# Rotation of the PSUM banks that hold the hidden layer of the feed-forward stage

A Trainium2 kernel in raw Bass, reviewed for correctness before it was run.

## The reference

~~~python
import numpy as np
import jax
import jax.numpy as jnp
def _softmax(x, axis=-1):
    return jax.nn.softmax(x, axis=axis)
def _gelu(x):
    return jax.nn.gelu(x, approximate=True)
def _silu(x):
    return jax.nn.silu(x)
def _sigmoid(x):
    return jax.nn.sigmoid(x)
def _layernorm(x, axis=-1, eps=1e-05):
    m = jnp.mean(x, axis=axis, keepdims=True)
    v = jnp.var(x, axis=axis, keepdims=True)
    return (x - m) / jnp.sqrt(v + eps)
def _scatter_add(tgt, idx, src, axis=0):
    return tgt.at[idx].add(src)
def _segment_sum(src, seg, n):
    return jax.ops.segment_sum(src, seg, n)
kernel_name = 'mk_pixart_seq_d1_seqx_r4_915f68'
def setup_inputs(seed: int=0):
    np.random.seed(seed)
    _w = jnp.asarray
    def _rec_inputs():
        import jax
        import jax.numpy as jnp
        _rk = jax.random.key(seed)
        x = -0.0005207 + 1.001 * jax.random.normal(jax.random.fold_in(_rk, 1), (4, 512, 256), jnp.float32)
        _lenS = 512 - jax.random.randint(jax.random.fold_in(_rk, 7), (4,), 0, max(1, 512 // 4) + 1, jnp.int32)
        _lenS2 = 512 - jax.random.randint(jax.random.fold_in(_rk, 8), (4,), 0, max(1, 512 // 4) + 1, jnp.int32)
        cond_1024 = 0.000887014 + 1.03683 * jax.random.normal(jax.random.fold_in(_rk, 11), (4, 256), jnp.float32)
        _ctx_768P = jax.random.normal(jax.random.fold_in(_rk, 12), (4, 16, 192), jnp.float32)
        _ctx_768c = jax.random.dirichlet(jax.random.fold_in(_rk, 512), 0.3 * jnp.ones((16,), jnp.float32), (4, 512))
        _ctx_768t = jnp.einsum('bsk,bkd->bsd', _ctx_768c, _ctx_768P)
        _ctx_768t = _ctx_768t * jax.lax.rsqrt(jnp.mean(jnp.square(_ctx_768t)) + 1e-12) * 0.953939
        ctx_768 = 0.000599585 + 1.00006 * (_ctx_768t + 0.3 * jax.random.normal(jax.random.fold_in(_rk, 612), (4, 512, 192), jnp.float32))
        return (x, cond_1024, ctx_768)
    x, cond_1024, ctx_768 = _rec_inputs()
    def _L0_xcond_setup():
        import jax, jax.numpy as jnp
        import numpy as np
        B, N, M = (2, 256, 128)
        D, H, DH = (256, 16, 64)
        MID = H * DH
        DC = 192
        MULT = 4
        EPS = 1e-05
        def _ln(x, w, b):
            mu = jnp.mean(x, -1, keepdims=True)
            var = jnp.mean((x - mu) ** 2, -1, keepdims=True)
            return (x - mu) * jax.lax.rsqrt(var + EPS) * w + b
        def _sincos(n, d):
            inv = 1.0 / 10000.0 ** (jnp.arange(0, d, 2, dtype=jnp.float32) / d)
            ang = jnp.arange(n, dtype=jnp.float32)[:, None] * inv[None, :]
            return (jnp.sin(ang), jnp.cos(ang))
        def _rope(x, sin, cos):
            s = sin[None, None]
            c = cos[None, None]
            xe = x[..., ::2]
            xo = x[..., 1::2]
            re = xe * c - xo * s
            ro = xe * s + xo * c
            return jnp.stack((re, ro), axis=-1).reshape(x.shape)
        def _heads(t):
            b, n, _ = t.shape
            return t.reshape(b, n, H, DH).transpose(0, 2, 1, 3)
        def _attn(xq, ctx, wq, wkv, wo, bo):
            q = _heads(xq @ wq)
            k, v = jnp.split(ctx @ wkv, 2, axis=-1)
            k = _heads(k)
            v = _heads(v)
            sq, cq = _sincos(q.shape[2], DH)
            sk, ck = _sincos(k.shape[2], DH)
            q = _rope(q, sq, cq)
            k = _rope(k, sk, ck)
            sim = jnp.einsum('bhnd,bhmd->bhnm', q, k) * DH ** (-0.5)
            a = jax.nn.softmax(sim, axis=-1)
            o = jnp.einsum('bhnm,bhmd->bhnd', a, v)
            o = o.transpose(0, 2, 1, 3).reshape(xq.shape[0], xq.shape[1], MID)
            return o @ wo + bo
        def _adaln(x, c, lw, lb, gw, gb, bw, bb):
            g = (c @ gw + gb)[:, None, :]
            bt = (c @ bw + bb)[:, None, :]
            return _ln(x, lw, lb) * (1.0 + g) + bt
        ks = jax.random.split(jax.random.key(seed), 24)
        s = 0.02
        inp = {'x': jax.random.normal(ks[0], (B, N, D), jnp.float32), 'cond': jax.random.normal(ks[1], (B, D), jnp.float32), 'context': jax.random.normal(ks[2], (B, M, DC), jnp.float32), 'ln1_w': jnp.ones((D,), jnp.float32), 'ln1_b': jnp.zeros((D,), jnp.float32), 'g1_w': jax.random.normal(ks[3], (D, D), jnp.float32) * s, 'g1_b': jnp.zeros((D,), jnp.float32), 'b1_w': jax.random.normal(ks[4], (D, D), jnp.float32) * s, 'b1_b': jnp.zeros((D,), jnp.float32), 'ln2_w': jnp.ones((D,), jnp.float32), 'ln2_b': jnp.zeros((D,), jnp.float32), 'g2_w': jax.random.normal(ks[5], (D, D), jnp.float32) * s, 'g2_b': jnp.zeros((D,), jnp.float32), 'b2_w': jax.random.normal(ks[6], (D, D), jnp.float32) * s, 'b2_b': jnp.zeros((D,), jnp.float32), 'sa_wq': jax.random.normal(ks[7], (D, MID), jnp.float32) * s, 'sa_wkv': jax.random.normal(ks[8], (D, 2 * MID), jnp.float32) * s, 'sa_wo': jax.random.normal(ks[9], (MID, D), jnp.float32) * s, 'sa_bo': jnp.zeros((D,), jnp.float32), 'ca_lnc_w': jnp.ones((DC,), jnp.float32), 'ca_lnc_b': jnp.zeros((DC,), jnp.float32), 'ca_wq': jax.random.normal(ks[10], (D, MID), jnp.float32) * s, 'ca_wkv': jax.random.normal(ks[11], (DC, 2 * MID), jnp.float32) * s, 'ca_wo': jax.random.normal(ks[12], (MID, D), jnp.float32) * s, 'ca_bo': jnp.zeros((D,), jnp.float32), 'ff_w1': jax.random.normal(ks[13], (D, MULT * D), jnp.float32) * s, 'ff_b1': jnp.zeros((MULT * D,), jnp.float32), 'ff_w2': jax.random.normal(ks[14], (MULT * D, D), jnp.float32) * s, 'ff_b2': jnp.zeros((D,), jnp.float32)}
        return inp
    _L0_xcond_all = _L0_xcond_setup()
    _L0_xcond_in = {k: v for k, v in _L0_xcond_all.items() if k in ('ln1_w', 'ln1_b', 'g1_w', 'g1_b', 'b1_w', 'b1_b', 'ln2_w', 'ln2_b', 'g2_w', 'g2_b', 'b2_w', 'b2_b', 'sa_wq', 'sa_wkv', 'sa_wo', 'sa_bo', 'ca_lnc_w', 'ca_lnc_b', 'ca_wq', 'ca_wkv', 'ca_wo', 'ca_bo', 'ff_w1', 'ff_b1', 'ff_w2', 'ff_b2')}
    del _L0_xcond_all
    return {'x': x, 'cond_1024': cond_1024, 'ctx_768': ctx_768, 'L0_xcond_ln1_w': _L0_xcond_in['ln1_w'], 'L0_xcond_ln1_b': _L0_xcond_in['ln1_b'], 'L0_xcond_g1_w': _L0_xcond_in['g1_w'], 'L0_xcond_g1_b': _L0_xcond_in['g1_b'], 'L0_xcond_b1_w': _L0_xcond_in['b1_w'], 'L0_xcond_b1_b': _L0_xcond_in['b1_b'], 'L0_xcond_ln2_w': _L0_xcond_in['ln2_w'], 'L0_xcond_ln2_b': _L0_xcond_in['ln2_b'], 'L0_xcond_g2_w': _L0_xcond_in['g2_w'], 'L0_xcond_g2_b': _L0_xcond_in['g2_b'], 'L0_xcond_b2_w': _L0_xcond_in['b2_w'], 'L0_xcond_b2_b': _L0_xcond_in['b2_b'], 'L0_xcond_sa_wq': _L0_xcond_in['sa_wq'], 'L0_xcond_sa_wkv': _L0_xcond_in['sa_wkv'], 'L0_xcond_sa_wo': _L0_xcond_in['sa_wo'], 'L0_xcond_sa_bo': _L0_xcond_in['sa_bo'], 'L0_xcond_ca_lnc_w': _L0_xcond_in['ca_lnc_w'], 'L0_xcond_ca_lnc_b': _L0_xcond_in['ca_lnc_b'], 'L0_xcond_ca_wq': _L0_xcond_in['ca_wq'], 'L0_xcond_ca_wkv': _L0_xcond_in['ca_wkv'], 'L0_xcond_ca_wo': _L0_xcond_in['ca_wo'], 'L0_xcond_ca_bo': _L0_xcond_in['ca_bo'], 'L0_xcond_ff_w1': _L0_xcond_in['ff_w1'], 'L0_xcond_ff_b1': _L0_xcond_in['ff_b1'], 'L0_xcond_ff_w2': _L0_xcond_in['ff_w2'], 'L0_xcond_ff_b2': _L0_xcond_in['ff_b2']}
def reference(x, cond_1024, ctx_768, L0_xcond_ln1_w, L0_xcond_ln1_b, L0_xcond_g1_w, L0_xcond_g1_b, L0_xcond_b1_w, L0_xcond_b1_b, L0_xcond_ln2_w, L0_xcond_ln2_b, L0_xcond_g2_w, L0_xcond_g2_b, L0_xcond_b2_w, L0_xcond_b2_b, L0_xcond_sa_wq, L0_xcond_sa_wkv, L0_xcond_sa_wo, L0_xcond_sa_bo, L0_xcond_ca_lnc_w, L0_xcond_ca_lnc_b, L0_xcond_ca_wq, L0_xcond_ca_wkv, L0_xcond_ca_wo, L0_xcond_ca_bo, L0_xcond_ff_w1, L0_xcond_ff_b1, L0_xcond_ff_w2, L0_xcond_ff_b2):
    import jax
    import jax.numpy as jnp
    def _L0_xcond_ref(x, cond, context, ln1_w, ln1_b, g1_w, g1_b, b1_w, b1_b, ln2_w, ln2_b, g2_w, g2_b, b2_w, b2_b, sa_wq, sa_wkv, sa_wo, sa_bo, ca_lnc_w, ca_lnc_b, ca_wq, ca_wkv, ca_wo, ca_bo, ff_w1, ff_b1, ff_w2, ff_b2):
        import jax, jax.numpy as jnp
        import numpy as np
        B, N, M = (2, 256, 128)
        D, H, DH = (256, 16, 64)
        MID = H * DH
        DC = 192
        MULT = 4
        EPS = 1e-05
        def _ln(x, w, b):
            mu = jnp.mean(x, -1, keepdims=True)
            var = jnp.mean((x - mu) ** 2, -1, keepdims=True)
            return (x - mu) * jax.lax.rsqrt(var + EPS) * w + b
        def _sincos(n, d):
            inv = 1.0 / 10000.0 ** (jnp.arange(0, d, 2, dtype=jnp.float32) / d)
            ang = jnp.arange(n, dtype=jnp.float32)[:, None] * inv[None, :]
            return (jnp.sin(ang), jnp.cos(ang))
        def _rope(x, sin, cos):
            s = sin[None, None]
            c = cos[None, None]
            xe = x[..., ::2]
            xo = x[..., 1::2]
            re = xe * c - xo * s
            ro = xe * s + xo * c
            return jnp.stack((re, ro), axis=-1).reshape(x.shape)
        def _heads(t):
            b, n, _ = t.shape
            return t.reshape(b, n, H, DH).transpose(0, 2, 1, 3)
        def _attn(xq, ctx, wq, wkv, wo, bo):
            q = _heads(xq @ wq)
            k, v = jnp.split(ctx @ wkv, 2, axis=-1)
            k = _heads(k)
            v = _heads(v)
            sq, cq = _sincos(q.shape[2], DH)
            sk, ck = _sincos(k.shape[2], DH)
            q = _rope(q, sq, cq)
            k = _rope(k, sk, ck)
            sim = jnp.einsum('bhnd,bhmd->bhnm', q, k) * DH ** (-0.5)
            a = jax.nn.softmax(sim, axis=-1)
            o = jnp.einsum('bhnm,bhmd->bhnd', a, v)
            o = o.transpose(0, 2, 1, 3).reshape(xq.shape[0], xq.shape[1], MID)
            return o @ wo + bo
        def _adaln(x, c, lw, lb, gw, gb, bw, bb):
            g = (c @ gw + gb)[:, None, :]
            bt = (c @ bw + bb)[:, None, :]
            return _ln(x, lw, lb) * (1.0 + g) + bt
        attn_in = _adaln(x, cond, ln1_w, ln1_b, g1_w, g1_b, b1_w, b1_b)
        x = _attn(attn_in, attn_in, sa_wq, sa_wkv, sa_wo, sa_bo) + x
        cross_in = _adaln(x, cond, ln1_w, ln1_b, g1_w, g1_b, b1_w, b1_b)
        ctx_n = _ln(context, ca_lnc_w, ca_lnc_b)
        x = _attn(cross_in, ctx_n, ca_wq, ca_wkv, ca_wo, ca_bo) + x
        ffn_in = _adaln(x, cond, ln2_w, ln2_b, g2_w, g2_b, b2_w, b2_b)
        h = jax.nn.gelu(ffn_in @ ff_w1 + ff_b1, approximate=False)
        x = h @ ff_w2 + ff_b2 + x
        return x
    x = _L0_xcond_ref(x, cond_1024, ctx_768, L0_xcond_ln1_w, L0_xcond_ln1_b, L0_xcond_g1_w, L0_xcond_g1_b, L0_xcond_b1_w, L0_xcond_b1_b, L0_xcond_ln2_w, L0_xcond_ln2_b, L0_xcond_g2_w, L0_xcond_g2_b, L0_xcond_b2_w, L0_xcond_b2_b, L0_xcond_sa_wq, L0_xcond_sa_wkv, L0_xcond_sa_wo, L0_xcond_sa_bo, L0_xcond_ca_lnc_w, L0_xcond_ca_lnc_b, L0_xcond_ca_wq, L0_xcond_ca_wkv, L0_xcond_ca_wo, L0_xcond_ca_bo, L0_xcond_ff_w1, L0_xcond_ff_b1, L0_xcond_ff_w2, L0_xcond_ff_b2)
    return x
_drawn_inputs = setup_inputs
def setup_inputs(seed=0):
    import zlib
    import numpy as np
    out = dict(_drawn_inputs(seed))
    spreads = {'L0_xcond_ln1_w': (1.0, 0.6),
     'L0_xcond_ln1_b': (0.0, 0.384),
     'L0_xcond_g1_b': (0.0, 0.8),
     'L0_xcond_b1_b': (0.0, 0.358),
     'L0_xcond_ln2_w': (1.0, 0.6),
     'L0_xcond_ln2_b': (0.0, 0.618),
     'L0_xcond_g2_b': (0.0, 0.693),
     'L0_xcond_b2_b': (0.0, 0.764),
     'L0_xcond_sa_bo': (0.0, 0.1),
     'L0_xcond_ca_lnc_w': (1.0, 0.6),
     'L0_xcond_ca_lnc_b': (0.0, 0.531),
     'L0_xcond_ca_bo': (0.0, 0.1),
     'L0_xcond_ff_b1': (0.0, 0.271),
     'L0_xcond_ff_b2': (0.0, 0.1)}
    factors = {'L0_xcond_g1_w': 7.83, 'L0_xcond_sa_wq': 8.0, 'L0_xcond_ca_wq': 8.0}
    for name, (base, spread) in spreads.items():
        noise = np.random.default_rng([zlib.crc32(name.encode()), seed]).standard_normal(out[name].shape)
        drawn = base * np.exp(spread * noise) if base else spread * noise
        out[name] = jnp.asarray(drawn.astype(out[name].dtype))
    for name, factor in factors.items():
        out[name] = (out[name] * factor).astype(out[name].dtype)
    return out
~~~

## The kernel before

This version passed the check below.

Parts that the change does not touch are left out, as marked.

~~~python
import concourse.bass as bass
from concourse import mybir
from contextlib import ExitStack
F32 = mybir.dt.float32
F32R = mybir.dt.float32r
ALU = mybir.AluOpType
ACT = mybir.ActivationFunctionType
AX = mybir.AxisListType
NB = 4
N = 512
TT = N // 128
D = 256
KT = D // 128
DC = 192
CK = DC // KT
DH = 64
H = 16
NP = H // 2
FF = 4 * D
FT = FF // 128
EPS = 1e-5
QKV = 3 * 128
WQKV = KT * QKV
WPACK = WQKV + D
PAIRS = 2 * NP * NB
QUADS = PAIRS // 2
FIRST = -4
JOBS = 2 * QUADS
SCALE = DH ** -0.5
LOADS = (5, 7)
def build(nc, x_d, ctx_d, pack_d, cond_d, ada_d, cols_d, ctxln_d, rows_d, w1_d, w2_d, rope_d, out_d):
    stack = ExitStack()
    with stack:
        attention_only = ExitStack()
        def sb(name, shape, dt=F32, where=stack):
            return where.enter_context(nc.sbuf_tensor(name, shape, dt))
        def sem(name):
            return stack.enter_context(nc.semaphore(name))
# ... lines 39 to 82 left out
        attention_only.close()
        w1_hi = sb("w1_hi", [128, KT, FF], F32R)
        w1_lo = sb("w1_lo", [128, KT, FF], F32R)
        w2_hi = sb("w2_hi", [128, FT, D], F32R)
        w2_lo = sb("w2_lo", [128, FT, D], F32R)
        w1_raw = sb("w1_raw", [128, KT, FF])
        w2_raw = sb("w2_raw", [128, FT, D])
        hid = sb("hid", [128, 4, N])
        hid_hi = sb("hid_hi", [128, 4, N], F32R)
        hid_lo = sb("hid_lo", [128, 4, N], F32R)
# ... lines 93 to 97 left out
        ps = stack.enter_context(nc.psum_tensor("ps", [128, 8, N], F32))
        def sum_ps(g):
            return ps[:, 6 if g == PAIRS - 1 else 0, :]
        av_ps = ps[:, 1, :]
        job_ps = (ps[:, 3, :], ps[:, 4, :])
        side_ps = (ps[:, 5, :], ps[:, 6, :])
        last_ps = (ps[:, 7, :], ps[:, 6, :])
        def ln_ps(n, r):
            return ps[:, (6 if n >= LAST - 1 else 1, 7)[r], :]
        def score_ps(i):
            return ps[:, 2 * (i % 2):2 * (i % 2) + 2, :]
        def peak_ps(i):
            return ps[:, 4 + 2 * (i % 2):6 + 2 * (i % 2), :]
        ada_in = sem("ada_in")
        ada2_in = sem("ada2_in")
# ... lines 113 to 171 left out
        X, C = 0, 1
# ... lines 173 to 176 left out
        LAST = len(order) - 1
# ... lines 178 to 191 left out
        STATS = 2 * TT + 1
        STEPS = 6
        ADA_STEPS = 4 * KT
# ... lines 195 to 373 left out
        def _(act):
            act.preload_act_table_set("natural_log_exp_and_others")
            act.dma_start(cond[:, :, :], cond_d).then_inc(ada_in, 16)
            act.dma_start(ada_w[:, 0:2, :, :], ada_d[:, 0:2]).then_inc(ada_in, 16)
            act.dma_start(cols[:, :], cols_d).then_inc(cols_in, 16)
            act.dma_start(rope_rows[:, 0, :, :], rope_d[:, 0, :, 2, 0:32]).then_inc(rope_in, 16)
            act.dma_start(rope_rows[:, 1, :, :], rope_d[:, 1, :, 2, 32:64]).then_inc(rope_in, 16)
            act.dma_start(ada_w[:, 2:4, :, :], ada_d[:, 2:4]).then_inc(ada2_in, 16)
            act.dma_start(ctx_ln[:, :, :], ctxln_d).then_inc(cols_in, 16)
            act.dma_start(bias_rows[:, :, :], rows_d.partition_broadcast(128)).then_inc(rows_in, 16)
            def guess_rstd(n):
                act.wait_ge(ln_step, STATS * (n + 1))
                act.activation(rstd[:, :], var_eps[:, :], ACT.Ln).then_inc(ln_guess, 1)
                act.wait_ge(ln_guess, 2 * n + 1)
                act.activation(rstd[:, :], rstd[:, :], ACT.Exp, scale=-0.5).then_inc(ln_guess, 1)
            def norm_rows(n):
                src, rows = source(n)
                act.wait_ge(ln_newton, STEPS * (n + 1))
                if n > 0:
                    act.wait_ge(ln_split, 2 * n)
                for tt in range(TT):
                    act.activation(z[:, tt, 0:KT * rows], src[:, tt, :], ACT.Identity, bias=centre[:, tt:tt + 1],
                                   scale=rstd[:, tt:tt + 1]).then_inc(ln_rows, 1)
            def norm(n, r):
                kind, b, ada = order[n]
                rows = source(n)[1]
                act.wait_ge(ln_turned, 2 * n + 2)
                if kind == X:
                    scale, shift = ada_scale[:, ada, r, b:b + 1], ada_shift[:, ada, r, b:b + 1]
                else:
                    scale, shift = ctx_ln[:, 0, r:r + 1], ctx_ln[:, 1, r:r + 1]
                high = (xn_hi if kind == X else ctx_hi)[0:rows, b, r, :]
                turned_rows = ln_ps(n, r)[0:rows, :]
                act.activation(y[0:rows, r, :], turned_rows, ACT.Identity, bias=shift, scale=scale)
                act.activation(high, turned_rows, ACT.Identity, bias=shift, scale=scale).then_inc(ln_scaled, 1)
            def split_weights(w, m):
                act.wait_ge(w_loaded, loads_until(w))
                if w > 0:
                    last = NB * w - 1
                    if m == 0:
                        act.wait_ge(projected, 4 * last + 2)
                    elif m == 1:
                        act.wait_ge(projected, 4 * last + 4)
                    elif m == 2:
                        act.wait_ge(v_projected, 2 * last + 2)
                    else:
                        act.wait_ge(o_projected, 2 * last + 2)
                if m < 2:
                    for kt in range(KT):
                        c = slice(kt * D, (kt + 1) * D)
                        copied = act.copy(w_hi[:, m, c].rearrange("p (e a f) -> p e a f", e=2, a=4),
                                          w_raw[:, m, c].rearrange("p (a e f) -> p e a f", e=2, a=4))
                    copied.then_inc(w_high, 1)
                else:
                    act.copy(w_hi[:, m, :], w_raw[:, m, :]).then_inc(w_high, 1)
            def exp(g, i):
                act.wait_ge(scored, 4 * g + i + 1)
                if g > 0:
                    act.wait_ge(averaged, 4 * (g - 1) + i + 1)
                    act.wait_ge(added, 3 * (g - 1) + max(i, 1))
                act.activation(probs[:, i, :, :], score_ps(i), ACT.Exp, scale=SCALE).then_inc(exped, 1)
            def guess_inverse(g):
                act.wait_ge(summed, g + 1)
                if g > 0:
                    act.wait_ge(inverted, g)
                act.activation(inv[:, :], sum_ps(g), ACT.Ln).then_inc(logged, 1)
                act.wait_ge(logged, g + 1)
                act.activation(inv[:, :], inv[:, :], ACT.Exp, scale=-1.0).then_inc(guessed, 1)
            def high_qk(g):
                act.wait_ge(landed, 128 * (2 * (g // 2) + 2))
                if g >= 2:
                    act.wait_ge(scored, 4 * (g - 2) + 4)
                act.copy(hi[:, g % 2, :, :], raw_qk[:, g % 4, :, :]).then_inc(qk_high, 1)
            def keep_av(g):
                act.wait_ge(averaged, 4 * g + 4)
                if g > 0:
                    act.wait_ge(o_ready, g)
                act.copy(av[:, :], av_ps).then_inc(av_kept, 1)
            def high_o(g):
                act.wait_ge(o_ready, g + 1)
                if g >= 2:
                    act.wait_ge(o_projected, 2 * (g // 2))
                act.copy(o_hi[:, g % 2, :], sum_ps(g)).then_inc(o_high, 1)
            def keep_v(u, r):
                act.wait_ge(v_projected, 2 * u + r + 1)
                if u >= 2:
                    act.wait_ge(averaged, 4 * (2 * u - 3) + 4)
                act.copy(v[:, u % 2, 2 * r:2 * r + 2, :],
                         side_ps[r].rearrange("p (t d) -> p t d", t=2)).then_inc(v_kept, 1)
            def split_ffw(m, c):
                cut = slice(c * N, (c + 1) * N)
                if m == 0:
                    act.wait_ge(v_projected, 2 * QUADS)
                    act.wait_ge(ffw_loaded, 16)
                    high, raw = w1_hi.rearrange("p k f -> p (k f)"), w1_raw.rearrange("p k f -> p (k f)")
                else:
                    act.wait_ge(ffw2_loaded, 16)
                    high, raw = w2_hi.rearrange("p k f -> p (k f)"), w2_raw.rearrange("p k f -> p (k f)")
                act.copy(high[:, cut], raw[:, cut]).then_inc(ffw_high, 1)
            def period(p):
                u = p // 2
                if is_pair(p):
                    for i in range(TT):
                        exp(p, i)
                if is_pair(p - 1):
                    guess_inverse(p - 1)
                if is_pair(p + 2):
                    high_qk(p + 2)
                n = stats_in.get(p)
                at_once = n is not None and norm_at[n][3]
                if at_once:
                    guess_rstd(n)
                    norm_rows(n)
                if is_pair(p - 1):
                    high_o(p - 1)
                if is_pair(p):
                    keep_av(p)
                if n is not None and not at_once:
                    guess_rstd(n)
                keeps_v = p % 2 == 1 and is_quad(u + 1)
                for r in range(2):
                    if p in turned_in:
                        norm(turned_in[p], r)
                    if keeps_v:
                        keep_v(u + 1, r)
                n = rows_in_period.get(p)
                if n is not None and not norm_at[n][3]:
                    norm_rows(n)
                if p in split_in:
                    split_weights(*split_in[p])
                if p in (PAIRS - 2, PAIRS - 1):
                    for c in range(4):
                        split_ffw(p - PAIRS + 2, c)
            split_weights(0, 0)
            act.wait_ge(rope_in, 32)
            for s in range(2):
                act.copy(eo[:, s, :].rearrange("p (t h f) -> p t h f", t=TT, h=4),
                         rope_rows[:, s, :, :].unsqueeze(2).broadcast_to([128, TT, 4, 32])).then_inc(rope_wide, 1)
            act.wait_ge(rope_turned, 1)
            act.copy(rope[:, :, :], ps[:, 1:3, :]).then_inc(rope_kept, 1)
            split_weights(0, 1)
            guess_rstd(0)
            norm_rows(0)
            act.wait_ge(cols_in, 32)
            act.wait_ge(ada_step, ADA_STEPS)
            norm(0, 0)
            norm(0, 1)
            split_weights(0, 2)
            split_weights(0, 3)
            act.wait_ge(ada_step, 2 * ADA_STEPS)
            for p in range(FIRST, PAIRS):
                period(p)
            def gelu(b, f):
                act.wait_ge(hid_mm, 8 * b + f + 1)
                if f >= 4:
                    act.wait_ge(hid_split, 8 * b + f - 3)
                act.activation(hid[:, f % 4, :], ps[:, (f + 2) % 4, :], ACT.Gelu,
                               bias=cols[:, 8 * KT + f:8 * KT + f + 1]).then_inc(hid_ready, 1)
            norm_rows(LAST - 1)
            gelu(0, 0)
            gelu(0, 1)
            gelu(0, 2)
            act.preload_act_table_set("natural_log_exp_and_others")
            guess_inverse(PAIRS - 1)
            gelu(0, 3)
            high_o(PAIRS - 1)
            gelu(0, 4)
            gelu(0, 5)
            norm(LAST - 1, 0)
            norm(LAST - 1, 1)
            gelu(0, 6)
            gelu(0, 7)
            act.preload_act_table_set("natural_log_exp_and_others")
            guess_rstd(LAST)
            gelu(1, 0)
            norm_rows(LAST)
            for f in range(1, 5):
                gelu(1, f)
            norm(LAST, 0)
            norm(LAST, 1)
            for f in range(5, FT):
                gelu(1, f)
            for b in range(2, NB):
                for f in range(FT):
                    gelu(b, f)
        @block.tensor
        def _(pe):
            def modulate(a):
                pe.wait_ge(*((ada_in, 32), (ada2_in, 16))[a])
                for m in (2 * a, 2 * a + 1):
                    for kt in range(KT):
                        for kc in range(KT):
                            mm = pe.matmul(side_ps[a][:, (m * KT + kt) * NB:(m * KT + kt + 1) * NB],
                                           ada_w[:, m, kc, kt * 128:(kt + 1) * 128], cond[:, kc, :],
                                           start=(kc == 0), stop=(kc == KT - 1))
                mm.then_inc(ada_mm, 1)
            def turn_rope():
                pe.wait_ge(const_ready, 6)
                pe.wait_ge(rope_wide, 2)
                for s in range(2):
                    for tt in range(TT):
                        mm = pe.transpose(ps[:, 1 + s, tt * 128:(tt + 1) * 128],
                                          eo[:, s, tt * 128:(tt + 1) * 128], ident[:, :])
                mm.then_inc(rope_turned, 1)
            def parts(out, a_hi, a_lo, b_hi, b_lo, first=True, last=True):
                pe.matmul(out, a_hi, b_hi, start=first, stop=False)
                pe.matmul(out, a_hi, b_lo, start=False, stop=False)
                return pe.matmul(out, a_lo, b_hi, start=False, stop=last)
            def norm(n, r):
                rows = source(n)[1]
                if r == 0:
                    pe.wait_ge(ln_rows, TT * (n + 1))
                    if 0 < n < LAST - 1 and norm_at[n][2] > 0:
                        pe.wait_ge(av_kept, norm_at[n][2] + 1)
                out = ln_ps(n, r)
                for tt in range(TT):
                    mm = pe.transpose(out[0:rows, tt * 128:(tt + 1) * 128],
                                      z[:, tt, r * rows:(r + 1) * rows], ident[:, :])
                mm.then_inc(ln_turned, 1)
            def project(j):
                u, k = divmod(j, 2)
                w, b, phase = quad(u)
                pe.wait_ge(w_split, 4 * w + k + 1)
                pe.wait_ge(ln_split, 2 * norm_of(X, phase, b) + 2)
                if k == 1 and phase == 1:
                    pe.wait_ge(ln_split, 2 * norm_of(C, 0, b) + 2)
                    rows, a_hi, a_lo = CK, ctx_hi, ctx_lo
                else:
                    rows, a_hi, a_lo = 128, xn_hi, xn_lo
                for e in range(2):
                    if 0 < j < 4:
                        pe.wait_ge(roped, 2 * (j - 1) + e + 1)
                    for kt in range(KT):
                        c = slice(kt * 256 + e * 128, kt * 256 + (e + 1) * 128)
                        mm = parts(job_ps[e], w_hi[0:rows, k, c], w_lo[0:rows, k, c],
                                   a_hi[0:rows, b, kt, :], a_lo[0:rows, b, kt, :], kt == 0, kt == KT - 1)
                    mm.then_inc(projected, 1)
            def project_v(u, r):
                w, b, phase = quad(u)
                if r == 0:
                    pe.wait_ge(w_split, 4 * w + 3)
                    if u == 0:
                        pe.wait_ge(ada_step, 2 * ADA_STEPS)
                rows, a_hi, a_lo = (CK, ctx_hi, ctx_lo) if phase == 1 else (128, xn_hi, xn_lo)
                for t in range(2):
                    cut = slice((2 * r + t) * 128, (2 * r + t + 1) * 128)
                    for kt in range(KT):
                        c = slice(kt * 256, (kt + 1) * 256)
                        mm = parts(side_ps[r][:, t * D:(t + 1) * D], a_hi[0:rows, b, kt, cut], a_lo[0:rows, b, kt, cut],
                                   w_hi[0:rows, 2, c], w_lo[0:rows, 2, c], kt == 0, kt == KT - 1)
                mm.then_inc(v_projected, 1)
            def project_out(u, r):
                w = quad(u)[0]
                if r == 0:
                    pe.wait_ge(o_low, 2 * u + 2)
                    pe.wait_ge(w_split, 4 * w + 4)
                out = last_ps[r] if u == QUADS - 1 else side_ps[r]
                for t in range(2):
                    cut = slice((2 * r + t) * 128, (2 * r + t + 1) * 128)
                    for a in range(2):
                        c = slice(a * D, (a + 1) * D)
                        mm = parts(out[:, t * D:(t + 1) * D], o_hi[:, a, cut], o_lo[:, a, cut],
                                   w_hi[:, 3, c], w_lo[:, 3, c], a == 0, a == 1)
                mm.then_inc(o_projected, 1)
            def side_free(p, r):
                u = p // 2
                if p % 2 == 0 and is_quad(u - 1):
                    pe.wait_ge(o_added, 2 * (u - 1) + r + 1)
                if p % 2 == 1 and is_quad(u + 1):
                    pe.wait_ge(v_kept, 2 * (u + 1) + r + 1)
            def score(g, kt):
                if kt == 0:
                    pe.wait_ge(qk_low, g + 1)
                    pe.wait_ge(max_landed, 32 * (g + 1))
                    if g > 0:
                        pe.wait_ge(av_kept, g)
                    if g > 1:
                        pe.wait_ge(o_low, g - 1)
                    if g - 1 in turned_in:
                        pe.wait_ge(ln_scaled, 2 * turned_in[g - 1] + 1)
                if kt >= 2:
                    pe.wait_ge(exped, 4 * g + kt - 1)
                cut = slice(kt * 128, (kt + 1) * 128)
                out = score_ps(kt)
                half = (slice(0, DH), slice(DH, 128))
                q_hi, k_hi = hi[:, g % 2, 0, :], hi[:, g % 2, 1, :]
                q_lo, k_lo = lo[:, g % 4, 0, :], lo[:, g % 4, 1, :]
                for h in range(2):
                    pe.matmul(out[:, h, :], pick[half[h], :], max_rows[half[h], :], start=True, stop=False)
                for h in range(2):
                    pe.matmul(out[:, h, :], k_hi[half[h], cut], q_hi[half[h], :], start=False, stop=False)
                for h in range(2):
                    pe.matmul(out[:, h, :], k_hi[half[h], cut], q_lo[half[h], :], start=False, stop=False)
                for h in range(2):
                    mm = pe.matmul(out[:, h, :], k_lo[half[h], cut], q_hi[half[h], :], start=False, stop=True)
                mm.then_inc(scored, 1)
            def peak(g, i):
                p = g - 1
                if i == 0:
                    pe.wait_ge(qk_high, g + 1)
                    if is_job(p + 3):
                        pe.wait_ge(roped, 2 * (p + 3) + 2)
                if i < 2:
                    side_free(p - 1, i)
                    if i == 1 and p - 1 in turned_in:
                        pe.wait_ge(ln_scaled, 2 * turned_in[p - 1] + 2)
                else:
                    pe.wait_ge(maxed, 4 * g + i - 1)
                cut = slice(i, N, TT)
                out = peak_ps(i)
                for h in range(2):
                    half = slice(DH * h, DH * h + DH)
                    mm = pe.matmul(out[:, h, :], hi[half, g % 2, 0, cut], hi[half, g % 2, 1, :], start=True, stop=True)
                mm.then_inc(peaked, 1)
            def total(g):
                pe.wait_ge(added, 3 * g + 3)
                if is_pair(g + 1):
                    pe.wait_ge(exped, 4 * (g + 1) + 3)
                else:
                    pe.wait_ge(o_added, 2 * (QUADS - 1))
                for h in range(2):
                    mm = pe.matmul(sum_ps(g)[DH * h:DH * h + DH, :], ones[:, :], acc[:, g % 2, h, :], start=True, stop=True)
                mm.then_inc(summed, 1)
            def average(g, kt):
                u, a = divmod(g, 2)
                if kt == 0:
                    pe.wait_ge(v_kept, 2 * u + 2)
                    pe.wait_ge(exped, 4 * g + 3)
                elif kt == 3:
                    pe.wait_ge(exped, 4 * g + 4)
                for h in range(2):
                    c = a * 128 + h * DH
                    mm = pe.matmul(av_ps[DH * h:DH * h + DH, :], v[:, u % 2, kt, c:c + DH], probs[:, kt, h, :],
                                   start=(kt == 0), stop=(kt == TT - 1))
                mm.then_inc(averaged, 1)
            def period(p):
                u = p // 2
                for i in range(TT):
                    if is_pair(p):
                        score(p, i)
                    if is_pair(p + 1):
                        peak(p + 1, i)
                if is_pair(p - 1):
                    total(p - 1)
                if is_pair(p):
                    for kt in range(TT):
                        average(p, kt)
                if is_pair(p + 1):
                    pe.wait_ge(maxed, 4 * (p + 1) + 4)
                if is_job(p + 4):
                    project(p + 4)
                n = turned_in.get(p)
                if n is not None:
                    norm(n, 0)
                    norm(n, 1)
                if p % 2 == 0 and is_quad(u - 1):
                    project_out(u - 1, 0)
                    project_out(u - 1, 1)
                if p % 2 == 1 and is_quad(u + 1):
                    project_v(u + 1, 0)
                    project_v(u + 1, 1)
            turn_rope()
            norm(0, 0)
            norm(0, 1)
            modulate(0)
            modulate(1)
            for p in range(FIRST, PAIRS):
                period(p)
            def mlp(b):
                pe.wait_ge(ln_split, 2 * (norm_of(X, 2, 0) + b) + 2)
                def hidden(f):
                    if f >= 4:
                        pe.wait_ge(hid_ready, 8 * b + f - 3)
                    if b == 0 and f == 2:
                        pe.wait_ge(o_low, PAIRS - 1)
                    if b == 0 and f == 3:
                        pe.wait_ge(av_kept, PAIRS)
                    cut = slice(f * 128, (f + 1) * 128)
                    for kt in range(KT):
                        mm = parts(ps[:, (f + 2) % 4, :], w1_hi[:, kt, cut], w1_lo[:, kt, cut],
                                   xn_hi[:, b, kt, :], xn_lo[:, b, kt, :], kt == 0, kt == KT - 1)
                    mm.then_inc(hid_mm, 1)
                def down(f):
                    if f == 0 and b > 0:
                        pe.wait_ge(y_added, b)
                    pe.wait_ge(hid_split, 8 * b + f + 1)
                    for tt in range(TT):
                        out = ps[:, 4 + tt // 2, tt % 2 * D:(tt % 2 + 1) * D]
                        cut = slice(tt * 128, (tt + 1) * 128)
                        high, low = hid_hi[:, f % 4, cut], hid_lo[:, f % 4, cut]
                        for n, (a, c) in enumerate(((high, w2_hi), (high, w2_lo), (low, w2_hi))):
                            mm = pe.matmul(out, a, c[:, f, :], start=(f == 0 and n == 0 and tt % 2 == 0),
                                           stop=(f == FT - 1 and n == 2), skip_group_check=True)
                    mm.then_inc(y_step, 1)
                def blocks(first, last):
                    for f in range(first, last):
                        if f + 3 < FT:
                            hidden(f + 3)
                        down(f)
                for f in range(3):
                    hidden(f)
                if b == 0:
                    total(PAIRS - 1)
                    pe.wait_ge(ffw_split, 8)
                    blocks(0, 3)
                    project_out(QUADS - 1, 0)
                    project_out(QUADS - 1, 1)
                    blocks(3, 5)
                    pe.wait_ge(o_added, 2 * QUADS)
                    norm(LAST - 1, 0)
                    norm(LAST - 1, 1)
                    blocks(5, FT)
                elif b == 1:
                    blocks(0, 4)
                    pe.wait_ge(ln_scaled, 2 * LAST)
                    norm(LAST, 0)
                    norm(LAST, 1)
                    blocks(4, FT)
                else:
                    blocks(0, FT)
            pe.wait_ge(ffw_split, 4)
            pe.wait_ge(o_added, 2 * (QUADS - 1))
            for b in range(NB):
                mlp(b)
        @block.vector
        def _(dve):
            def gamma(a, kt, beta=0):
                at = ((2 * a + beta) * KT + kt) * NB
                return side_ps[a][:, at:at + NB]
            def col(j, kt):
                return cols[:, j * KT + kt:j * KT + kt + 1]
            def modulate(a):
                dve.wait_ge(ada_mm, a + 1)
                dve.wait_ge(cols_in, 32)
                for kt in range(KT):
                    dve.tensor_scalar(ada_g1[:, a, kt, :], gamma(a, kt), col(4 * a + 2, kt), 1.0, ALU.add, ALU.add)\
                       .then_inc(ada_step, 1)
                at = 4 * KT * a + KT
                dve.wait_ge(ada_step, at)
                for kt in range(KT):
                    dve.scalar_tensor_tensor(ada_gb[:, a, kt, :], ada_g1[:, a, kt, :], col(4 * a + 1, kt),
                                             gamma(a, kt, 1), ALU.mult, ALU.add).then_inc(ada_step, 1)
                for kt in range(KT):
                    dve.tensor_scalar(ada_scale[:, a, kt, :], ada_g1[:, a, kt, :], col(4 * a, kt), None, ALU.mult)\
                       .then_inc(ada_step, 1)
                dve.wait_ge(ada_step, at + 2 * KT)
                for kt in range(KT):
                    dve.tensor_scalar(ada_shift[:, a, kt, :], ada_gb[:, a, kt, :], col(4 * a + 3, kt), None, ALU.add)\
                       .then_inc(ada_step, 1)
            def norm_stats(n):
                kind, b, _ = order[n]
                src = source(n)[0]
                if kind == C:
                    dve.wait_ge(ctx_loaded, 16 * (b + 1))
                elif n < NB:
                    dve.wait_ge(x_in[b], 16)
                else:
                    sublayer = (n - NB) // NB
                    dve.wait_ge(o_added, 2 * (NB * (NP // 2 * sublayer - 1) + b) + 2)
                for tt in range(TT):
                    dve.bn_stats(stats[:, tt, :], src[:, tt, :]).then_inc(ln_step, 1)
                dve.wait_ge(ln_step, STATS * n + TT)
                if n > 0:
                    dve.wait_ge(ln_rows, TT * n)
                for tt in range(TT):
                    dve.bn_aggr(mean_var[:, tt, :], stats[:, tt, :]).then_inc(ln_step, 1)
                dve.wait_ge(ln_step, STATS * n + 2 * TT)
                dve.tensor_scalar(var_eps[:, :], mean_var[:, :, 1], EPS, None, ALU.add).then_inc(ln_step, 1)
            def split_weights(w, m):
                dve.wait_ge(w_high, 4 * w + m + 1)
                if m < 2:
                    for kt in range(KT):
                        c = slice(kt * D, (kt + 1) * D)
                        split = dve.tensor_tensor(w_lo[:, m, c].rearrange("p (e a f) -> p e a f", e=2, a=4),
                                                  w_raw[:, m, c].rearrange("p (a e f) -> p e a f", e=2, a=4),
                                                  w_hi[:, m, c].rearrange("p (e a f) -> p e a f", e=2, a=4),
                                                  ALU.subtract)
                    split.then_inc(w_split, 1)
                else:
                    dve.tensor_tensor(w_lo[:, m, :], w_raw[:, m, :], w_hi[:, m, :], ALU.subtract)\
                       .then_inc(w_split, 1)
            def peak(g, i):
                dve.wait_ge(peaked, 4 * g + i + 1)
                if i == 0 and g > 1:
                    dve.wait_ge(max_landed, 32 * (g - 1))
                dve.tensor_reduce(neg_max[:, g % 2, :, i], peak_ps(i), AX.X, ALU.max, negate=True).then_inc(maxed, 1)
            def normalise(g):
                dve.wait_ge(guessed, g + 1)
                o_ps = sum_ps(g)
                dve.scalar_tensor_tensor(o_ps, o_ps, -1.0, inv[:, :], ALU.mult, ALU.mult).then_inc(corrected, 1)
                dve.wait_ge(corrected, g + 1)
                dve.scalar_tensor_tensor(o_ps, o_ps, 2.0, inv[:, :], ALU.add, ALU.mult).then_inc(inverted, 1)
                dve.wait_ge(inverted, g + 1)
                dve.wait_ge(av_kept, g + 1)
                dve.tensor_tensor(o_ps, o_ps, av[:, :], ALU.mult).then_inc(o_ready, 1)
            def low_o(g):
                dve.wait_ge(o_high, g + 1)
                dve.tensor_tensor(o_lo[:, g % 2, :], sum_ps(g), o_hi[:, g % 2, :], ALU.subtract).then_inc(o_low, 1)
            def low_qk(g):
                dve.wait_ge(qk_high, g + 1)
                dve.tensor_tensor(lo[:, g % 4, :, :], raw_qk[:, g % 4, :, :], hi[:, g % 2, :, :], ALU.subtract)\
                   .then_inc(qk_low, 1)
            def rotate(j, e):
                dve.wait_ge(projected, 2 * j + e + 1)
                if j == 0:
                    dve.wait_ge(rope_kept, 1)
                elif e == 0:
                    dve.wait_ge(rotated, 2 * j)
                dve.tensor_tensor(tmp[:, e, :, :], job_ps[e].unsqueeze(1).broadcast_to([128, 2, N]), rope[:, :, :],
                                  ALU.mult).then_inc(roped, 1)
            def add_out(u, r):
                _, b, phase = quad(u)
                if r == 0:
                    dve.wait_ge(biased, NB * phase + b + 1)
                dve.wait_ge(o_projected, 2 * u + r + 1)
                rows = x[:, b, 2 * r:2 * r + 2, :]
                out = last_ps[r] if u == QUADS - 1 else side_ps[r]
                dve.tensor_tensor(rows, out.rearrange("p (t d) -> p t d", d=D), rows, ALU.add)\
                   .then_inc(o_added, 1)
            def split_ffw(m, c):
                cut = slice(c * N, (c + 1) * N)
                dve.wait_ge(ffw_high, 4 * m + c + 1)
                high, low, raw = ((w1_hi, w1_lo, w1_raw), (w2_hi, w2_lo, w2_raw))[m]
                flat = [t.rearrange("p k f -> p (k f)") for t in (high, low, raw)]
                dve.tensor_tensor(flat[1][:, cut], flat[2][:, cut], flat[0][:, cut], ALU.subtract)\
                   .then_inc(ffw_split, 1)
            def period(p):
                u = p // 2
                if is_pair(p + 1):
                    for i in range(TT):
                        peak(p + 1, i)
                n = stats_in.get(p)
                if n is not None:
                    norm_stats(n)
                if is_pair(p - 1):
# ... lines 909 to 937 left out
            def split_hid(b, f):
                dve.wait_ge(hid_ready, 8 * b + f + 1)
                if f >= 4:
                    dve.wait_ge(y_step, 8 * b + f - 3)
                dve.tensor_copy(hid_hi[:, f % 4, :], hid[:, f % 4, :]).then_inc(hid_rounded, 1)
                dve.wait_ge(hid_rounded, 8 * b + f + 1)
                dve.tensor_tensor(hid_lo[:, f % 4, :], hid[:, f % 4, :], hid_hi[:, f % 4, :], ALU.subtract)\
                   .then_inc(hid_split, 1)
            def add_y(b):
                dve.wait_ge(biased, 2 * NB + b + 1)
                dve.wait_ge(y_step, 8 * b + 8)
                rows = x[:, b, :, :].rearrange("p t d -> p (t d)")
                dve.tensor_tensor(rows, ps[:, 4:6, :].rearrange("p a n -> p (a n)"), rows, ALU.add)\
                   .then_inc(y_added, 1)
            for f in range(3):
# ... lines 953 to 978 left out
def kernel(**inputs):
# ... lines 980 to 1023 left out
    args = [nc.dram_tensor(n, a.shape, mybir.dt.from_np(a.dtype), kind="ExternalInput").ap()
            for n, a in arrays.items()]
    out = nc.dram_tensor("out", (NB, N, D), F32, kind="ExternalOutput").ap()
# ... lines 1027 to 1029 left out
~~~

## The change

The feed-forward stage cycles its hidden-layer products through PSUM banks 0 to 3, one bank per block of 128 hidden units. The change moves the starting point of the cycle, so that block f uses bank `(f + 3) % 4` instead of `(f + 2) % 4`. The matmuls in `hidden` and the `Gelu` that reads them move together, so producer and consumer agree. Banks 4 and 5 remain the down-projection accumulator, and banks 6 and 7 remain with the last norms and the last output projection.

~~~diff
--- before.py
+++ after.py
@@ -526,9 +526,9 @@
             def gelu(b, f):
                 act.wait_ge(hid_mm, 8 * b + f + 1)
                 if f >= 4:
                     act.wait_ge(hid_split, 8 * b + f - 3)
-                act.activation(hid[:, f % 4, :], ps[:, (f + 2) % 4, :], ACT.Gelu,
+                act.activation(hid[:, f % 4, :], ps[:, (f + 3) % 4, :], ACT.Gelu,
                                bias=cols[:, 8 * KT + f:8 * KT + f + 1]).then_inc(hid_ready, 1)
             norm_rows(LAST - 1)
             gelu(0, 0)
             gelu(0, 1)
@@ -749,9 +749,9 @@
                     if b == 0 and f == 3:
                         pe.wait_ge(av_kept, PAIRS)
                     cut = slice(f * 128, (f + 1) * 128)
                     for kt in range(KT):
-                        mm = parts(ps[:, (f + 2) % 4, :], w1_hi[:, kt, cut], w1_lo[:, kt, cut],
+                        mm = parts(ps[:, (f + 3) % 4, :], w1_hi[:, kt, cut], w1_lo[:, kt, cut],
                                    xn_hi[:, b, kt, :], xn_lo[:, b, kt, :], kt == 0, kt == KT - 1)
                     mm.then_inc(hid_mm, 1)
                 def down(f):
                     if f == 0 and b > 0:
~~~

## The check

The check is the build for the chip, then a run in the instruction-level simulator with its race detector on. The run must end, and the outputs must be finite and agree with the reference within bounds. The ways it can end:

A. it passes
B. a data race: two accesses to the same memory (SBUF, PSUM or DRAM) that nothing orders, a PSUM bank conflict among them
C. a semaphore race: a wait that different increments can meet, or an increment or clear that is not ordered with a wait and can change what the wait sees
D. deadlock or hang: instructions wait on each other for ever, whether the build finds the cycle, the simulator stops, or the run times out
E. NaN or inf turns up in an output or on the way
F. wrong values: finite, but they differ from the reference by more than the check allows
G. a read of memory that was never written or still holds another tile's data, or an access out of bounds
H. the build refuses the kernel: no space, an operand or instruction that the hardware rules do not allow, or a check of the builder such as low-precision accumulation
I. the chip stops the program with an error

## The review, before the run

**New mapping.** Blocks f = 0, 1, 2, 3 used banks 2, 3, 0, 1 and now use banks 3, 0, 1, 2. Both sides changed: `parts(ps[:, (f + 3) % 4, :], ...)` and `ps[:, (f + 3) % 4, :], ACT.Gelu`. Values, shapes and dtypes are otherwise untouched.

**Steady state.** Blocks f and f+4 share a bank. `hidden(f)` for f >= 4 waits for `hid_ready` at 8b+f-3, which is the Gelu of block f-4. Across batches, `down(7)` waits for `hid_split` at 8b+8, which follows every Gelu of that batch. This is safe and does not depend on the rotation.

**Entry to the stage (b = 0).** This is the place that deserves the least trust. Banks 0 to 3 have just served attention, and two guards are keyed to f and did not move:
- `if b == 0 and f == 2: pe.wait_ge(o_low, PAIRS - 1)` protected bank 0.
- `if b == 0 and f == 3: pe.wait_ge(av_kept, PAIRS)` protected bank 1.

**Bank 0, now `hidden(1)`.** PAIRS is 64. `sum_ps(62)` is bank 0, because only pair 63 goes to bank 6. On PE, period 63 runs the scores, `total(62)` and `average(63, ...)`. Bank 0 is still live after that:
- ACT reads it in `guess_inverse(62)`.
- DVE rewrites it in place three times in `normalise(62)`.
- ACT reads it in `high_o(62)`.
- DVE reads it in `low_o(62)`, which raises `o_low` to 63.

The PE waits between `total(62)` and `hidden(1)` include these:
- `exped` up to 256, which comes before `guess_inverse(62)` on ACT.
- `ffw_split` >= 4. ACT makes these halves at the end of period 62. The DVE call is in omitted lines but probably mirrors it, ahead of `low_o(62)`.
- `o_added` >= 62, meaning quad 30. ACT's tail runs `norm_rows(LAST - 1)` with no `guess_rstd(LAST - 1)`, so those statistics belong to a period. They wait for that same `o_added`, and `norm_stats` stands ahead of the block guarded by `is_pair(p - 1)`. The count is therefore reached before `normalise(62)`.
- `ln_split` for the first feed-forward norm, which depends on quad 28 and falls a few periods earlier.

None of these covers the chain on bank 0. `hidden(1)` can issue a `start=True` matmul into it while ACT and DVE still work there. By duration this is likely to overlap. After the last exp, PE needs only one `average` step and the six matmuls of `hidden(0)`. The ACT/DVE chain is seven dependent 512-column operations, of about 0.6 µs each by the Trainium skill's ScalarE and VectorE timings.

The old order put the `o_low` wait directly in front of the bank 0 write. The wait now comes one block too late.

**Bank 1, now `hidden(2)`.** `av_ps` of pair 63 is read by `keep_av(63)`, which raises `av_kept` to 64. `hidden(2)` waits only for `o_low` >= 63. `low_o(62)` needs `o_high` >= 63, and ACT runs `high_o(62)` before `keep_av(63)`. So `o_low` = 63 does not show that `keep_av(63)` has finished. The two may happen not to overlap, since `keep_av` and `low_o` start together, but no semaphore orders them.

**Banks 3 and 2, now `hidden(0)` and `hidden(3)`.** Their last users are the odd score tiles. `average(63, 3)` waits for `exped` = 256, so both are free. The `av_kept` wait on f = 3 is harmless there.

**Deadlock.** No wait or increment changed, and `o_low` = 63 does not depend on any `hidden` block. No new cycle appears.

**Consequence.** The Trainium skill's PSUM page says TensorE writes and other engines' accesses to one bank and quadrant must be kept apart by semaphores, even at different addresses. Here the addresses coincide too. If no detector stopped it, the normalised output of pair 62 could be corrupted. The race detector should report first.

**Build, space, uninitialised reads.** Nothing is allocated, and every bank index stays in 0 to 3.

Chances: A 3%, B 89%, C 1%, D 1%, E 1%, F 4%, G 0.5%, H 0.2%, I 0.3%.

Forecast: B.

## The result

The version failed with a data race.

~~~text
PsumBankConflict: PSUM bank conflict (core 0): PE WRITE(ps) and the earlier DVE READ(ps) both use PSUM bank 0, partitions 0-31, and nothing orders them: the earlier instruction is DVE instruction #973 and engine PE is only synchronized with DVE instructions through #972. Two engines may not access one 2048-byte PSUM bank within the same 32-partition quadrant at the same time, reads included and whether or not their bytes overlap (here partitions 0-127 on DVE and 0-127 on PE): the bank is one single-ported RAM per partition and the hardware does not arbitrate. On trn2 the NEFF runs to completion and NRT reports TRAINIUM_NC_ERROR_TYPE_PSUM_COLLISION (NRT_EXEC_COMPLETED_WITH_ERR, code 1004), a colliding read can return corrupted data and a colliding Activation or DVE write is mostly dropped; measured for every pairing of a PE write, an Activation read or write and a DVE read or write in one block, clean across quadrants and across banks. Order the two with a semaphore wait, or put them on different banks. (neuron-cc's scheduler fences such pairs, in a pass concourse does not run; Tile serializes the accesses to each PSUM bank.)
Prior Instruction I-14627 : DVE TensorTensor wait:S[o_high]>=63 out=[dt.float32r@o_lo_set:[[1024, 128], [1, 512]]] in=[dt.float32@ps_set:[[4096, 128], [1, 512]], dt.float32r@o_hi_set:[[1024, 128], [1, 512]]] op=AluOpType.subtract  update:S[o_low]++1
Current Instruction I-11882 :  PE Matmult out=[dt.float32@ps_set:[[4096, 128], [1, 512]]] in=[dt.float32r@xn_hi_set:[[4096, 128], [1, 512]], dt.float32r@w1_hi_set+128:[[2048, 128], [1, 128]]] start_tensor_calc=True stop_tensor_calc=False tile_size=(128, 128) tile_position=(0, 0) 
~~~

## The repair

A later version passed the same check. Against the failing version:

~~~diff
--- before.py
+++ after.py
@@ -738,22 +738,23 @@
             modulate(0)
             modulate(1)
             for p in range(FIRST, PAIRS):
                 period(p)
             def mlp(b):
                 pe.wait_ge(ln_split, 2 * (norm_of(X, 2, 0) + b) + 2)
                 def hidden(f):
                     if f >= 4:
                         pe.wait_ge(hid_ready, 8 * b + f - 3)
+                    if b == 0 and f == 1:
+                        pe.wait_ge(o_low, PAIRS - 1)
                     if b == 0 and f == 2:
-                        pe.wait_ge(o_low, PAIRS - 1)
-                    if b == 0 and f == 3:
                         pe.wait_ge(av_kept, PAIRS)
+                        pe.wait_ge(ln_scaled, 2 * (LAST - 1))
                     cut = slice(f * 128, (f + 1) * 128)
                     for kt in range(KT):
                         mm = parts(ps[:, (f + 3) % 4, :], w1_hi[:, kt, cut], w1_lo[:, kt, cut],
                                    xn_hi[:, b, kt, :], xn_lo[:, b, kt, :], kt == 0, kt == KT - 1)
                     mm.then_inc(hid_mm, 1)
                 def down(f):
                     if f == 0 and b > 0:
                         pe.wait_ge(y_added, b)
                     pe.wait_ge(hid_split, 8 * b + f + 1)
~~~

## Why

**The fault.** The change moved block f of the hidden layer from bank `(f + 2) % 4` to `(f + 3) % 4`. It left the two entry guards tied to the old block numbers: `if b == 0 and f == 2:` before `pe.wait_ge(o_low, PAIRS - 1)`, and `if b == 0 and f == 3:` before `pe.wait_ge(av_kept, PAIRS)`. Bank 0 is now written by f = 1 and bank 1 by f = 2, so each guard comes one block too late for the bank it protected.

**The message.** PAIRS is 2 · 8 · 4 = 64.

- The prior instruction waits for `S[o_high]>=63`. In `low_o` that count is g + 1, so g = 62. It reads `sum_ps(62)`, which is bank 0 because only pair 63 uses bank 6. It is the last use of bank 0 by attention, and it raises `o_low` to 63.
- The current instruction has the operand `w1_hi_set+128`. That is column 128 with kt = 0, so f = 1. `xn_hi_set` has no offset, so b = 0. It is the first matmul of `parts` in `hidden(1)`, and (1 + 3) % 4 = 0.

In PE order, `hidden(1)` comes before `hidden(2)`, where the `o_low` wait still stands. PE therefore reaches the write with no proof that DVE #973 has finished.

PE was already ordered after DVE #972. `normalise(62)` must precede `low_o(62)` on DVE: `o_high` = 63 needs `high_o(62)`, which waits for `o_ready` = 63. If the numbers follow DVE program order, the in-place rewrites of bank 0 were therefore ordered, and the reported gap on DVE is `low_o(62)`.

**The repair.** `if b == 0 and f == 1:` with `pe.wait_ge(o_low, PAIRS - 1)` removes the reported conflict. PE now waits for bank 0's last reader before it writes there. Since `low_o(62)` waits for `o_high`, ACT's read in `high_o(62)` is covered as well. This is a true ordering and not a silenced check, and the new rotation stays.

The other two lines sit on f = 2 and concern bank 1, so they do not touch the reported pair.

- `pe.wait_ge(av_kept, PAIRS)` now precedes the write to bank 1, where `av_ps` lives.
- `pe.wait_ge(ln_scaled, 2 * (LAST - 1))` is new. It waits until every norm up to LAST - 2 has been scaled. `ln_ps(n, 0)` is bank 1 for n < LAST - 1, so ACT reads bank 1 in `norm(LAST - 2, 0)`.

A second look at the old order shows why a new wait may be needed. Bank 1 used to be written by `hidden(3)`, which is issued inside `blocks(0, 3)`, after `pe.wait_ge(ffw_split, 8)`. ACT makes the last of those halves at the end of its period 63, after any `norm` of that period. `hidden(2)` runs before that wait, so the move lost an implicit ordering as well.

**What the evidence does not settle.** The run stopped at the first conflict, so no run shows whether bank 1 also conflicted, or which of the two f = 2 waits is necessary. The period in which norm LAST - 2 is turned is set in omitted lines. If it is 63, PE's `norm` there may already wait for `av_kept` = 64; that would also explain synchronisation through #972. A DVE weight split placed before `low_o(62)` could explain it too.

## On a chip

It could do harm on a chip. The tool message and the Trainium skill's PSUM page say the hardware does not arbitrate a PE write against a DVE read of the same bank and quadrant: the run ends with status 1004 and the read can return wrong data, and here the write also destroys the very values that `low_o(62)` needs. Whether the two meet in time on a chip is not run.

## The review in hindsight

The forecast was right, and one step decided it: "two guards are keyed to f and did not move", followed by bank 0 becoming `hidden(1)`. The tool named that bank, and the operands and wait it printed identify that block and `low_o(62)`.

Flaws remain. "None of these covers the chain on bank 0" holds for the last step, `low_o(62)`, but the review went on to treat the whole chain as unordered. The message shows PE ordered through DVE #972, which takes in `normalise(62)` if the numbers follow DVE order, so the seven-operation overlap estimate counts work that was already ordered. The list of PE waits after `total(62)` left out a possible `norm` in PE's period 63, whose wait on `av_kept` is printed. If that wait is for 64, `keep_av(63)` was also ordered before `hidden(2)`, so the review's "no semaphore orders them" is not established.

The bank 1 paragraph names only `av_ps`. The printed line `return ps[:, (6 if n >= LAST - 1 else 1, 7)[r], :]` puts every earlier norm's first half in bank 1 as well. The review also did not notice that the old writer of bank 1, `hidden(3)`, stood behind `pe.wait_ge(ffw_split, 8)`. The repair adds an `ln_scaled` wait in `hidden(2)`, the new first writer of bank 1.

## What to carry to other kernels

When a rotation of buffers or banks is shifted, relist for each bank its last users in the previous stage, on every engine, and its new first writer, and check every guard that is keyed to the old index: one that protects a bank from its previous owner has to stand before the bank's new first writer, unless an earlier wait already covers it. Agreement between producer and consumer of the new data says nothing about the previous owner. Look also for orderings that the old place got for free from a wait standing between two blocks, because a writer moved ahead of that wait can lose them. List every alias of the banks, here `sum_ps`, `av_ps`, `job_ps`, `score_ps` and `ln_ps`, and the direct slices of `ps`.
